# A change to a kernel

A Trainium2 kernel in raw Bass. Each change is traced through the code before it is run; then its result is given, and at the end why.

## The inputs

The reference program's inputs, by name, type and shape:

~~~text
L0_attn_x: float32 [8, 512, 128]
L0_attn_W1q: float32 [128, 128]
L0_attn_b1q: float32 [128]
L0_attn_W2q: float32 [128, 128]
L0_attn_b2q: float32 [128]
L0_attn_W1k: float32 [128, 128]
L0_attn_b1k: float32 [128]
L0_attn_W2k: float32 [128, 128]
L0_attn_b2k: float32 [128]
L0_attn_W1v: float32 [128, 128]
L0_attn_b1v: float32 [128]
L0_attn_W2v: float32 [128, 128]
L0_attn_b2v: float32 [128]
L0_attn_ln_w: float32 [128]
L0_attn_ln_b: float32 [128]
L0_ffn_w_gate: float32 [352, 128]
L0_ffn_w_up: float32 [352, 128]
L0_ffn_w_down: float32 [128, 352]
L1_attn_Wq: float32 [128, 1024]
L1_attn_bq: float32 [1024]
L1_attn_Wk: float32 [128, 64]
L1_attn_bk: float32 [64]
L1_attn_Wv: float32 [128, 64]
L1_attn_bv: float32 [64]
L1_attn_Wo: float32 [1024, 128]
L1_attn_bo: float32 [128]
L1_ffn_Wg: float32 [128, 8]
L1_ffn_bg: float32 [8]
L1_ffn_W1: float32 [8, 128, 512]
L1_ffn_b1: float32 [8, 512]
L1_ffn_W2: float32 [8, 512, 128]
L1_ffn_b2: float32 [8, 128]
~~~

## The kernel

This version passes the check below. Parts that the changes do not touch are left out, as marked.

~~~python
from contextlib import ExitStack
import numpy as np
import concourse.bass as bass
from concourse import mybir
F32 = mybir.dt.float32
F32R = mybir.dt.float32r
U32 = mybir.dt.uint32
ALU = mybir.AluOpType
ACT = mybir.ActivationFunctionType
X = mybir.AxisListType.X
P = 128
EPS = 1e-5
BLOCK = 16
FP4_MAX = 6.0
class Ring:
    def __init__(self, banks, order, base=None):
# ... lines 17 to 22 left out
    def at(self, name):
        bank, before = self.place[name]
        return bank, self.base(bank) + before
class Links:
    def __init__(self, engine, semaphore, base):
        self.engine, self.semaphore, self.base, self.count = engine, semaphore, base, 0
    def __call__(self, instruction, between=lambda: None):
        instruction.then_inc(self.semaphore, 1)
        self.count += 1
        value = self.base + self.count
        value = value if isinstance(value, int) else self.engine.snap(self.engine.to_reg(value))
        between()
        self.engine.wait_ge(self.semaphore, value)
def two_layers(nc, a, out):
    NB, S, D = a["L0_attn_x"].shape
    TT = S // P
    I0 = a["L0_ffn_w_gate"].shape[0]
    DK = a["L1_attn_Wk"].shape[1]
    H = a["L1_attn_Wq"].shape[1] // DK
    E = a["L1_ffn_Wg"].shape[1]
    HID = a["L1_ffn_W1"].shape[2]
    HC = HID // P
    IC = -(-I0 // P)
    IW = [min(P, I0 - P * c) for c in range(IC)]
    NBI, NBD = I0 // BLOCK, D // BLOCK
    SCALE0 = 1.0 / float(np.sqrt(np.float32(D * 256)))
    SCALE1 = 1.0 / float(np.sqrt(DK))
    assert (D, DK, TT, HC) == (P, 64, 4, 4) and H % 4 == 0
    ATT = H * TT
    STEPS = ATT + E * HC
    LAG = 3
    WIDE = 2
    PARTS = 4
    HEADS = 4
    LEAD = 3
    RAW = 6
# ... lines 59 to 72 stand in the diff
        return ("o", *divmod(k, TT)) if k < ATT else ("ye", *divmod(k - ATT, HC))
    def step_of(kind, n, c):
# ... lines 75 to 84 stand in the diff
        if LEAD < ahead <= H and c == 0:
            uses.append(("mx", ahead - 1, TT - 1))
        if ahead < H:
# ... lines 88 to 100 stand in the diff
            7: [("s0", j) for j in range(TT)], 9: ["o0"], 13: ["xqt"], 15: [("g0", i) for i in range(TT)],
            17: [("u0", 0)], 19: [("u0", 1), ("ht", 0)], 21: [("dn", 0), ("u0", 2), ("ht", 1)],
            23: [("dn", 1), ("u0", 3), ("ht", 2)], 25: [("dn", 2), ("ht", 3)], 27: [("dn", 3)],
        }.get(s, [])
    def pe_order(first, last):
        order = []
        for k in range(STEPS):
            order += small_uses(k)
            if k == TURN_AT and not first:
                order.append("yt")
# ... lines 111 to 121 stand in the diff
                                    for which in ((True, False), (False, False), (False, True)))
    wide_order = []
    for k in range(STEPS + LAG):
        if k >= LAG and job(k - LAG)[2] == 0:
            wide_order.append(job(k - LAG)[:2])
    OUTB = 2
    per_row_out = Ring(OUTB, wide_order).total
    scratch_g = nc.dram_tensor("gates_scratch", [E, S], F32, kind="Internal").ap()
    scratch_s = nc.dram_tensor("sums_scratch", [GROUP, S], F32, kind="Internal").ap()
    scratch_r = nc.dram_tensor("inverse_scratch", [GROUP, S], F32, kind="Internal").ap()
    ctx = ExitStack()
    with ctx:
        def sb(name, shape, dt=F32):
            return ctx.enter_context(nc.sbuf_tensor(name, shape, dt))
        def sem(name):
            return ctx.enter_context(nc.semaphore(name))
        w1_h, w1_l = sb("w1_h", [P, E, HID], F32R), sb("w1_l", [P, E, HID], F32R)
        w2_h, w2_l = sb("w2_h", [P, E * HC, P], F32R), sb("w2_l", [P, E * HC, P], F32R)
        wq_h, wq_l = sb("wq_h", [P, H, 2, DK], F32R), sb("wq_l", [P, H, 2, DK], F32R)
        wk_h, wk_l = sb("wk_h", [P, 2, DK], F32R), sb("wk_l", [P, 2, DK], F32R)
        wv_h, wv_l = sb("wv_h", [P, DK], F32R), sb("wv_l", [P, DK], F32R)
        wg_h, wg_l = sb("wg_h", [P, E], F32R), sb("wg_l", [P, E], F32R)
        wo = sb("wo", [P, H // 2, P])
        w0 = sb("w0", [P, 6, P])
        wg0, wu0 = sb("wg0", [P, I0]), sb("wu0", [P, I0])
        wd0 = sb("wd0", [P, IC, P])
        b0 = sb("b0", [P, 5])
        b2v_row, lnw_row, lnb_row = sb("b2v_row", [P, P]), sb("lnw_row", [P, P]), sb("lnb_row", [P, P])
        bq, bk = sb("bq", [P, H]), sb("bk", [P, 1])
        bv_row, bg_row = sb("bv_row", [P, DK]), sb("bg_row", [P, E])
        bo = sb("bo", [P, 1])
        b1, b2 = sb("b1", [P, E * HC]), sb("b2", [E, P])
        ident, causal = sb("ident", [P, P]), sb("causal", [P, P])
        earlier = sb("earlier", [P, E, E])
        ARENA = 7
        at = nc.sbuf_base + (-nc.sbuf_base) % 64
# ... lines 158 to 162 left out
        hid0, s0t, sg = over("hid0", [P, 3, S], 1), over("s0t", [P, TT, S], 1), over("sg", [P, TT, I0], 1)
# ... lines 164 to 172 left out
        x_h, x_l = sb("x_h", [P, S], F32R), sb("x_l", [P, S], F32R)
        next_h, next_l = over("next_h", [P, S], 0, F32R), over("next_l", [P, S], 6, F32R)
        k_hl, k_h1 = sb("k_hl", [P, S], F32R), sb("k_h1", [P, S], F32R)
        vf = t1[:, 0:TT * DK].rearrange("p (i d) -> p i d", i=TT)
        v_h, v_l = sb("v_h", [P, TT, P], F32R), sb("v_l", [P, TT, P], F32R)
        wide = sb("wide", [P, WIDE, S])
# ... lines 179 to 186 left out
        gp = sb("gp", [P, TT, E])
        gsel = sb("gsel", [P, TT, E])
        gcmp, geq = (t[:, 0:TT * E * E].rearrange("p (j o) -> p j o", o=E) for t in (t1, t2))
        gs = sb("gs", [P, 4, TT])
        gate_t = sb("gate_t", [E, S])
        prod = sb("prod", [P, S])
# ... lines 193 to 199 stand in the diff
        small_free = [sem(f"small_free{i}") for i in range(SMALL)]
        first_full, wide_full = sem("first_full"), sem("wide_full")
        lo_done, second_done = sem("lo_done"), sem("second_done")
        out_free = [sem(f"out_free{i}") for i in range(OUTB)]
        v_done = sem("v_done")
        k_rounded, xh_done, x_copied = sem("k_rounded"), sem("xh_done"), sem("x_copied")
        qh_done = sem("qh_done")
        m_loaded = [sem(f"m_loaded{i}") for i in range(2)]
        sums_stored, sums_loaded = sem("sums_stored"), sem("sums_loaded")
        inverted, inverse_stored = sem("inverted"), sem("inverse_stored")
        inv_loaded = [sem(f"inv_loaded{i}") for i in range(2)]
        normed = sem("normed")
        logits_ready, gate_exp = sem("logits_ready"), sem("gate_exp")
        gates_done, gates_stored = sem("gates_done"), sem("gates_stored")
        gate_loaded = [sem(f"gate_loaded{i}") for i in range(2)]
        y_ready, stored = sem("y_ready"), sem("stored")
        x1_done, x1_kept = sem("x1_done"), sem("x1_kept")
        x0_done, xq_done = sem("x0_done"), sem("xq_done")
# ... lines 218 to 224 stand in the diff
            pieces.append(("wq", n))
        for e in range(E):
            pieces += [("w1", e), ("w2", e)]
        w1_dram, w2_dram = a["L1_ffn_W1"], a["L1_ffn_W2"]
        def piece_source(kind, n):
            if kind == "wq":
                return a["L1_attn_Wq"][:, n * 512:(n + 1) * 512]
            if kind == "w1":
                return w1_dram[n]
            return w2_dram[n].rearrange("(c p) f -> p c f", p=P)
        def copies(w):
            return [w[..., d, :] for d in range(2)]
        def piece_parts(kind, n):
            if kind == "wq":
                return [copies(t[:, 8 * n:8 * n + 8]) for t in (wq_h, wq_l)]
            if kind == "w1":
                return [w1_h[:, n, :]], [w1_l[:, n, :]]
            return [[t[:, HC * n:HC * n + HC, :].rearrange("p c f -> p (c f)")] for t in (w2_h, w2_l)]
        def piece_staged(kind, n):
            src = staged(n)
            return src.rearrange("p (h d) -> p h d", d=DK) if kind == "wq" else src
# ... lines 246 to 253 stand in the diff
            i, before = ring.at(name)
            eng.wait_ge(free[i], before + 1)
        ring_end = Ring(SMALL, ["yt"], lambda i: ring_before.total[i] + first_row[i] + (NB - 2) * per_row[i]
                        + last_row[i])
        block = ctx.enter_context(nc.Block())
# ... lines 259 to 263 left out
        def rings(b, first, last):
            base = lambda i: ring_before.total[i] + (0 if first else b * per_row[i] + first_row[i] - per_row[i])
            return Ring(SMALL, pe_order(first, last), base), out_ring(b)
        def steps_before(b, first, k):
            return b * STEPS + (max(k, 0) if first else k)
        def out_ring(b):
# ... lines 270 to 302 stand in the diff
                dst = staged(n)
                if kind == "w2":
                    dst = dst.rearrange("p (c f) -> p c f", c=HC)
                sp.dma_start(dst, piece_source(kind, i)).then_inc(w_big[n % RAW], 16)
            class held:
                @staticmethod
                def wait_ge(semaphore, value):
                    value = value if isinstance(value, int) else sp.snap(sp.to_reg(value))
                    sp.wait_ge(ones_set, 2)
                    sp.wait_ge(semaphore, value)
            def store_m(ring, g):
                read_out(held, small_free, ring, ("mt", g))
                sp.dma_start(q_lm[DK:DK + 1, (2 * g) % HEADS:(2 * g) % HEADS + 2, :].bitcast(F32),
                             mrow[:, g % 2, :].bitcast(F32)).then_inc(m_loaded[g % 2], 16)
            def store_out(ring, b):
                read_out(held, small_free, ring, "yt")
                sp.dma_start(out[b].rearrange("(i p) d -> p i d", p=P), prod[:].rearrange("p (i d) -> p i d", i=TT))\
                  .then_inc(stored, 16)
            store_m(ring_before, 0)
            def row(b, first, last):
# ... lines 323 to 332 left out
                for k in range(STEPS):
                    h, c = divmod(k, TT)
                    for use in small_uses(k) + ([] if last else begin_uses(k)):
                        if use[0] == "mt":
                            store_m(ring, use[1])
                        if use == "gt":
                            for i in range(2):
                                held.wait_ge(gate_loaded[i], b * (E // 2) * 16)
                            read_out(held, small_free, ring, "gt")
                            sp.dma_start(scratch_g, gate_t[:]).then_inc(gates_stored, 16)
# ... lines 343 to 376 left out
                    if k == TURN_AT and not last:
                        held.wait_ge(x1_kept, b + 1)
                        sp.dma_start(xin[:], a["L0_attn_x"][b + 1].rearrange("(i p) d -> p i d", p=P))\
                          .then_inc(x_loaded, 16)
            rows_of(sp, row)
            store_out(ring_end, NB - 1)
            sp.wait_ge(stored, NB * 16)
        @block.gpsimd
        def _(pool):
            pool.memset(stage_gate, 0.0).then_inc(ones_set, 1)
            pool.memset(stage_up, 0.0).then_inc(ones_set, 1)
# ... lines 388 to 391 left out
            pool.affine_select(out=ident[:], in_=ident[:], compare_op=ALU.not_equal, fill=1.0, base=0,
                               pattern=[[-1, P]], channel_multiplier=1).then_inc(consts, 1)
            pool.affine_select(out=causal[:], in_=causal[:], compare_op=ALU.is_ge, fill=0.0, base=0,
                               pattern=[[1, P]], channel_multiplier=-1).then_inc(consts, 1)
            pool.affine_select(out=earlier[:], in_=earlier[:], compare_op=ALU.is_gt, fill=0.0, base=0,
# ... lines 397 to 402 stand in the diff
                    pool.tensor_tensor(part_l[:, k % PARTS, :], wide[:, k % WIDE, :],
                                       part_h[:, k % PARTS, :].bitcast(F32), ALU.subtract).then_inc(lo_done, 1)
# ... lines 405 to 411 stand in the diff
                then(ps_small[i]).then_inc(small_free[i], 1)
            def l0(ring, s):
                if s == 2:
                    drain(ring, "x0t", lambda ps: act.activation(x0t[:], ps[:], ACT.Identity))
                if s == 4:
                    for j, name in enumerate(("hq", "hk", "hv")):
                        drain(ring, name, lambda ps: act.activation(hid0[:, j, :], ps[:], ACT.Gelu, bias=b0[:, j:j + 1]))
                if s == 10:
                    drain(ring, "o0", lambda ps: act.activation(v0[:], ps[:].rearrange("p (i d) -> p i d", i=TT),
                                                                ACT.Identity))
                if s == 14:
                    drain(ring, "xqt", lambda ps: act.activation(xqt[:], ps[:], ACT.Identity))
                if s == 16:
                    for i in range(TT):
                        drain(ring, ("g0", i), lambda ps: act.activation(sg[:, i, :], ps[:, 0:I0], ACT.Silu))
                if s in (20, 22, 24, 26):
                    i = (s - 20) // 2
                    if i >= 2:
                        slot, m = ring.at(("dn", i - 2))
                        act.wait_ge(small_full[slot], m + 1)
                    last = IW[-1]
                    def out_of(ps):
                        act.activation(hqt[:, i % 2, 0:IC - 1, :],
                                       ps[:, 0:(IC - 1) * P].rearrange("p (c t) -> p c t", c=IC - 1), ACT.Identity)
                        return act.activation(hqt[0:last, i % 2, IC - 1, :], ps[0:last, (IC - 1) * P:IC * P],
                                              ACT.Identity)
                    drain(ring, ("ht", i), out_of)
            def round_q(ring, n, h, used):
                i, m = ring.at(("q", h))
                act.wait_ge(small_full[i], m + 1)
                act.wait_ge(first_full, used)
                act.activation(q_hh[:, h % HEADS, :], ps_small[i][:], ACT.Identity, bias=bq[:, h:h + 1])\
# ... lines 444 to 460 stand in the diff
            def split(n):
                kind, i = pieces[n]
                act.wait_ge(w_big[n % RAW], (n // RAW + 1) * 16)
# ... lines 464 to 474 stand in the diff
                    if n < 2:
                        w = (wg0, wu0)[n][:, P * c:P * c + IW[c]]
                        ps = ps_small[i][:, 0:IW[c]]
# ... lines 478 to 488 stand in the diff
            def row(b, first, last):
                ring, ring_out = rings(b, first, last)
                for k in range(STEPS):
                    h, c = divmod(k, TT)
                    kind, n, m = job(k)
                    act.wait_ge(first_full, b * STEPS + k + 1)
                    act.wait_ge(second_done, steps_before(b, first, k - PARTS + 1))
                    act.wait_ge(lo_done, steps_before(b, first, k - WIDE + 1))
                    for dst in (part_h[:, k % PARTS, :], wide[:, k % WIDE, :]):
                        if kind == "o":
                            ins = act.activation(dst, ps_first[k % 2][:], ACT.Exp, scale=SCALE1)
                        else:
# ... lines 501 to 513 stand in the diff
                        act.activation(gp[:], gp[:], ACT.Exp).then_inc(gate_exp, 1)
                    if c == TT - 1 and 1 <= h <= H:
                        o = h - 1
                        i, _ = ring_out.at(("o", o))
                        act.wait_ge(second_done, b * STEPS + step_of("o", o, TT))
                        act.wait_ge(normed, b * H + max(o - RAW + 1, 0))
                        act.activation(raw[:, o % RAW, :], ps_out[i][:], ACT.Identity)\
                           .then_inc(out_free[i], 1)
                    if k == WO_AT[0]:
                        drain(ring, ("wo", 0), lambda ps: act.activation(yacc[:], ps[:], ACT.Identity, bias=bo[:, 0:1]))
            rows_of(act, row)
        @block.vector
        def _(dve):
            def fp4(link, src, dst, blocks, last, tags=(None, None, None)):
                n = blocks * BLOCK
                v = lambda t: t.rearrange("p (b k) -> p b k", k=BLOCK)
                wide_ = lambda t: t.unsqueeze(2).to_broadcast([P, blocks, BLOCK])
                peak, scale, inverse = qs[:, 0, 0:blocks], qs[:, 1, 0:blocks], qs[:, 2, 0:blocks]
                link(dve.tensor_reduce(peak, v(src), X, ALU.max, apply_absolute_value=True))
                link(dve.tensor_scalar(scale, peak, 1.0 / FP4_MAX, 1e-12, ALU.mult, ALU.max))
                link(dve.reciprocal(inverse, scale))
                link(dve.tensor_scalar(inverse, inverse, 1.0 - 2.0 ** -22, None, ALU.mult))
                if tags[0] is not None:
                    yield tags[0]
                link(dve.tensor_tensor(v(t1[:, 0:n]), v(src), wide_(inverse), ALU.mult))
                link(dve.tensor_scalar(t2[:, 0:n].bitcast(U32), t1[:, 0:n].bitcast(U32), 0x7F800000, None,
                                       ALU.bitwise_and))
                if tags[1] is not None:
                    yield tags[1]
                link(dve.tensor_scalar(t2[:, 0:n], t2[:, 0:n], 1.0, 1.5 * 2.0 ** 22, ALU.max, ALU.mult))
                link(dve.tensor_tensor(t1[:, 0:n], t1[:, 0:n], t2[:, 0:n], ALU.add))
                link(dve.tensor_tensor(t1[:, 0:n], t1[:, 0:n], t2[:, 0:n], ALU.subtract))
                if tags[2] is not None:
                    yield tags[2]
                last(dve.tensor_tensor(v(dst), v(t1[:, 0:n]), wide_(scale), ALU.mult))
            def norm(link, dst, src, last, tag):
                for i in range(TT):
                    ins = dve.bn_stats(stats[:, i, :], src[:, i, :])
                link(ins, lambda: dve.wait_ge(consts, 5))
                for i in range(TT):
                    ins = dve.bn_aggr(mv[:, i, :], stats[:, i, :])
# ... lines 555 to 568 left out
                for i in range(TT):
                    ins = dve.tensor_scalar(dst[:, i, :], src[:, i, :], mv[:, i, 0:1], rs[:, 1, i:i + 1],
                                            ALU.subtract, ALU.mult)
                last(ins)
            def l0(ring, n, link):
                def full(name):
                    i, m = ring.at(name)
                    dve.wait_ge(small_full[i], m + 1)
# ... lines 577 to 581 left out
                yield from norm(link, xn, xin, lambda ins: ins.then_inc(x0_done, 1), 0)
                yield 2
                dve.wait_ge(x0_done, n + 1)
                quantise = fp4(link, xn[:].rearrange("p i d -> p (i d)"), xq[:], TT * NBD,
                               lambda ins: ins.then_inc(xq_done, 1), (2, 4, 8))
# ... lines 587 to 590 left out
                for j, name in enumerate(("qt", "kt")):
                    ps, free, _ = full(name)
                    dve.tensor_scalar(qk0[:, j, :], ps[:], b0[:, 3 + j:4 + j], None, ALU.add).then_inc(free, 1)
                ps, free, _ = full("v0")
# ... lines 595 to 597 left out
                for j in range(TT):
                    ps, free, _ = full(("s0", j))
                    last = dve.scalar_tensor_tensor(s0t[:, j, P * j:P * j + P], ps[:, P * j:P * j + P],
# ... lines 601 to 616 left out
                def down(i):
                    ps, free, m = full(("dn", i))
                    dve.tensor_tensor(xin[:, i, :], xin[:, i, :], ps[:, 0:P], ALU.add).then_inc(free, 1)
                for i in range(TT):
# ... lines 621 to 627 left out
                    dve.tensor_tensor(sg[:, i, :], sg[:, i, :], ps[:, 0:I0], ALU.mult).then_inc(free, 1)
                    dve.wait_ge(free, m)
                    yield from fp4(link, sg[:, i, :], sg[:, i, :], NBI, lambda ins: ins.then_inc(hq_done, 1),
# ... lines 631 to 636 left out
                yield from norm(link, xn, xin, lambda ins: ins.then_inc(x1_done, 1), 28)
            def lo_q(ring, n, h):
                i, m = ring.at(("q", h))
                dve.wait_ge(qh_done, n * H + h + 1)
                dve.scalar_tensor_tensor(q_lm[0:DK, h % HEADS, :], ps_small[i][0:DK, :], bq[0:DK, h:h + 1],
                                         q_hh[0:DK, h % HEADS, :].bitcast(F32), ALU.add, ALU.subtract)\
                   .then_inc(small_free[i], 1)
            def maximum(ring, h, j):
                i, m = ring.at(("mx", h, j))
                dve.wait_ge(small_full[i], m + 1)
                col = TT * (h % 2) + j
                dve.tensor_reduce(mneg[:, (h // 2) % 2, col:col + 1], ps_small[i][:], X, ALU.max, negate=True)\
                   .then_inc(small_free[i], 1)
            def copy_m(ring, n, g):
                i, m = ring.at(("mt", g))
                dve.wait_ge(small_full[i], m + 1)
                dve.wait_ge(m_loaded[g % 2], (n * (H // 4) + g // 2) * 16)
                dve.tensor_copy(mrow[:, g % 2, :], ps_small[i][0:2 * TT, 0:P]).then_inc(small_free[i], 1)
# ... lines 655 to 667 stand in the diff
                    if use == "v":
                        i, m = ring.at("v")
                        dve.wait_ge(small_full[i], m + 1)
                        dve.tensor_tensor(vf, ps_small[i][:, 0:TT * DK].rearrange("p (i d) -> p i d", i=TT),
                                          bv_row[:].unsqueeze(1).to_broadcast([P, TT, DK]), ALU.add)\
                           .then_inc(small_free[i], 1)
                        dve.wait_ge(small_free[i], m + 1)
                        link(dve.tensor_copy(v_h[:, :, 0:DK], vf))
                        dve.tensor_tensor(v_l[:, :, 0:DK], vf, v_h[:, :, 0:DK].bitcast(F32), ALU.subtract)\
                           .then_inc(v_done, 1)
                    if use[0] == "q":
                        lo_q(ring, n, use[1])
                    if use[0] == "mx":
# ... lines 681 to 712 stand in the diff
            read_out(dve, small_free, ring_before, "xt")
            assert link.count == N_BEGIN_LINKS
            def turned(ring, b):
                i, m = ring.at("yt")
                dve.wait_ge(small_full[i], m + 1)
                dve.wait_ge(x1_kept, b + 1)
                dve.tensor_tensor(prod[:].rearrange("p (i d) -> p i d", i=TT),
                                  ps_small[i][:].rearrange("p (i d) -> p i d", i=TT), x1[:], ALU.add)\
                   .then_inc(small_free[i], 1)
            def row(b, first, last):
                ring, ring_out = rings(b, first, last)
                link = Links(dve, dve_l1, b * N_L1_LINKS + N_BEGIN_LINKS)
                link0 = Links(dve, dve_l0, (b + 1) * N_L0_LINKS)
                dve.wait_ge(first_full, b * STEPS)
                dve.tensor_copy(x_h[:], next_h[:])
                dve.tensor_copy(x_l[:], next_l[:]).then_inc(x_copied, 1)
                over_e = lambda t: t.unsqueeze(2).to_broadcast([P, TT, E])
                def logits():
                    i, n = ring.at("gl")
                    dve.wait_ge(small_full[i], n + 1)
# ... lines 733 to 737 left out
                    dve.tensor_tensor(gp[:], gp[:], over_e(gs[:, 0, :]), ALU.subtract).then_inc(logits_ready, 1)
                def gates():
# ... lines 740 to 744 left out
                    for i in range(TT):
# ... lines 746 to 748 left out
                        last = dve.tensor_tensor(geq[:, E * i:E * i + E, :], other, this, ALU.is_equal)
# ... lines 750 to 764 left out
                def copy_gates():
                    i, n = ring.at("gt")
                    dve.wait_ge(small_full[i], n + 1)
                    dve.wait_ge(gates_stored, b * 16)
                    dve.tensor_copy(gate_t[:], ps_small[i][0:E, :]).then_inc(small_free[i], 1)
                def add_expert(link, ring_out, b, e):
                    i, n = ring_out.at(("ye", e))
                    dve.wait_ge(second_done, b * STEPS + step_of("ye", e, HC - 1) + 1)
                    dve.wait_ge(gate_loaded[e % 2], (b * (E // 2) + e // 2 + 1) * 16)
# ... lines 774 to 783 left out
                def finish(b):
                    add_expert(Links(dve, dve_last, b), out_ring(b), b, E - 1)
                    dve.tensor_tensor(acc[:], acc[:], yacc[:], ALU.add).then_inc(y_ready, 1)
                cuts, gate_cuts = l0(ring, b + 1, link0), gates()
                if not last:
                    next(cuts)
                for k in range(STEPS):
# ... lines 791 to 822 left out
                    if k in NORM_AT:
                        o = NORM_AT.index(k)
                        dve.wait_ge(inv_loaded[o % 2], (b * (H // 2) + o // 2 + 1) * 16)
                        if o == H // 2:
                            i, n = ring.at(("wo", 0))
                            dve.wait_ge(small_full[i], n + 1)
                        dve.tensor_tensor(on[DK * (o % 2):DK * (o % 2) + DK, (o // 2) % (H // 4), :],
                                          raw[0:DK, o % RAW, :], inv[0:DK, o % 2, :], ALU.mult).then_inc(normed, 1)
                    if k == WO_AT[1]:
                        i, n = ring.at(("wo", 1))
                        dve.wait_ge(small_full[i], n + 1)
                        read_out(dve, small_free, ring, ("wo", 0))
                        dve.tensor_tensor(yacc[:], yacc[:], ps_small[i][:], ALU.add).then_inc(small_free[i], 1)
# ... lines 836 to 844 left out
        def _(pe):
            def into(ring, name, fill):
                i, n = ring.at(name)
                pe.wait_ge(small_free[i], n)
                fill(ps_small[i]).then_inc(small_full[i], 1)
# ... lines 850 to 857 left out
            def l0(ring, n, s):
# ... lines 859 to 922 left out
            def query(ring, h, x_hi, x_lo):
                into(ring, ("q", h), lambda ps: three(ps[:], twice(wq_h[:, h]), twice(wq_l[:, h]), x_hi[:], x_lo[:]))
# ... lines 925 to 931 left out
            def by_token(x_hi, x_lo, w_h, w_l, n):
                def fill(ps):
                    for i in range(TT):
                        t = slice(P * i, P * i + P)
                        last = three(ps[:, n * i:n * i + n], x_hi[:, t], x_lo[:, t], w_h[:], w_l[:])
                    return last
                return fill
# ... lines 939 to 959 left out
            def second(b, k):
                kind, h, c = job(k)
# ... lines 962 to 972 left out
            def row(b, is_first, is_last):
                ring, ring_out = rings(b, is_first, is_last)
                def first(k):
                    pe.wait_ge(wide_full, steps_before(b, is_first, k - 1))
                    ps = ps_first[k % 2][:]
                    kind, h, c = job(k)
# ... lines 979 to 990 left out
                def project(half):
                    pe.wait_ge(normed, b * H + (half + 1) * (H // 2))
                    def fill(ps):
                        for g in range(H // 4):
                            last = pe.matmul(ps[:], wo[:, half * (H // 4) + g, :], on[:, g, :], start=(g == 0),
                                             stop=(half == 0 and g == H // 4 - 1))
                        if half:
                            last = pe.matmul(ps[:], b2[:], gate_t[:], start=False, stop=True)
                        return last
                    into(ring, ("wo", half), fill)
                def turn_gates(ps):
                    pe.wait_ge(gates_done, b + 1)
                    for i in range(TT):
                        last = pe.transpose(ps[0:E, P * i:P * i + P], gsel[:, i, :], ident[:])
                    return last
                for k in range(STEPS):
                    first(k)
                    if k < LAG and not is_first:
                        second(b - 1, STEPS + k - LAG)
# ... lines 1010 to 1023 stand in the diff
                        turn_output(ring, b - 1)
                    if k in WO_AT:
                        project(WO_AT.index(k))
# ... lines 1027 to 1041 stand in the diff
                        into(ring_before, ("wt", n, c),
                             lambda ps: pe.transpose(ps[:, 0:IW[c]], stage[0:IW[c], P * c:P * c + P],
                                                     ident[0:IW[c], 0:IW[c]]))
# ... lines 1045 to 1053 stand in the diff
            begun(ring_before, 0)
            rows_of(pe, row)
            turn_output(ring_end, NB - 1)
_OUT = ((8, 512, 128), "float32")
def kernel(**inputs):
# ... lines 1059 to 1062 left out
    laid = {name: _np.asarray(x) for name, x in inputs.items()}
    bq = laid["L1_attn_bq"].reshape(16, 64).T
    laid["L1_attn_bq"] = _np.concatenate([bq, bq], 0)
    bk = laid["L1_attn_bk"].reshape(64, 1)
    laid["L1_attn_bk"] = _np.concatenate([bk, bk], 0)
    laid["L1_ffn_b1"] = laid["L1_ffn_b1"].reshape(8 * 4, 128).T
# ... lines 1069 to 1079 left out
~~~

## The check

Each version is built for the chip and then run in the instruction-level simulator with its race detector on. The run must end, and the outputs must be finite and agree with the reference within bounds. A version can fail by a data race, a semaphore race, a deadlock, NaN or inf, wrong values, a read of memory that it has not written, or a refusal by the build. The simulator fills memory that was never written with NaN and refuses most reads of bytes that still belong to an earlier tile.

## Change 1, to the kernel above

~~~diff
--- before.py
+++ after.py
@@ -59,14 +59,12 @@
     GROUP = 4
     WO_AT = [ATT - 3 * TT + 2, ATT + 22]
     NORM_AT = [TT * (GROUP * (o // GROUP) + 7 + (o % GROUP) // 2) + 1 + 2 * (o % 2) for o in range(H)]
-    L0_AT = {1: 13, 2: 14, 3: 16, 4: 17, 5: 19, 7: 22, 9: 25, 10: 26, 13: 28, 14: 29, 15: 31, 16: 32}
-    for s in range(17, 29, 2):
-        L0_AT[s] = 34 + 2 * (s - 17)
-        L0_AT[s + 1] = L0_AT[s] + 1
+    L0_AT = {1: 16, 2: 17, 3: 18, 4: 18, 5: 20, 7: 23, 9: 26, 10: 27, 13: 28, 14: 29, 15: 31, 16: 31,
+             17: 33, 19: 38, 20: 39, 21: 43, 22: 44, 23: 48, 24: 49, 25: 53, 26: 54, 27: 56}
     L0_SLOTS = 29
-    L0_DVE = [9, 10, 11, 12, 14, 15, 17, 20, 23, 24, 27, 28, 29, 30, 31, 32] \
-        + [k for i in range(TT) for k in (35 + 4 * i, 36 + 4 * i, 37 + 4 * i)] + [51, 55, 56, 57, 58]
-    GATE_STEPS = [5, 6, 7, 8]
+    L0_DVE = [10, 12, 13, 15, 17, 18, 19, 21, 24, 25, 28, 29, 30, 31, 32, 33] \
+        + [k for i in range(TT) for k in (34 + 5 * i, 35 + 5 * i, 37 + 5 * i)] + [54, 57, 58, 59, 60]
+    GATE_STEPS = [6, 7, 9, 11]
     TURN_AT = 5
     GATES_AT = 20
     def job(k):
@@ -75,10 +73,8 @@
         return (TT if kind == "o" else HC) * n + c + (0 if kind == "o" else ATT)
     ADD_AT = {step_of("ye", e, HC - 1) + LAG + 1: e for e in range(E)}
     assert max(ADD_AT) - STEPS < TURN_AT
-    BEGIN_AT = {ATT + 2: "xt", ATT + 4: "k", ATT + 6: "v"}
-    for h in range(LEAD):
-        BEGIN_AT[ATT + 8 + 4 * h] = ("q", h)
-    BEGIN_AT[ATT + 22] = ("mt", 0)
+    BEGIN_AT = {ATT + 2: "xt", ATT + 5: "k", ATT + 8: ("q", 0), ATT + 10: "v", ATT + 12: ("q", 1),
+                ATT + 14: ("q", 2), ATT + 25: ("mt", 0)}
     def small_uses(k):
         (h, c), uses = divmod(k, TT), []
         ahead = h + LEAD
@@ -88,13 +84,13 @@
             uses.append(("q", ahead) if c == 0 else ("mx", ahead, c - 1))
         if c == 1 and h % 2 == 1 and h < H - 1:
             uses.append(("mt", (h + 1) // 2))
-        return uses + {1: ["gl"], 11: ["gt"]}.get(k, [])
+        return uses + {1: ["gl"], 12: ["gt"]}.get(k, [])
     def begin_uses(k):
         uses = [BEGIN_AT[k]] if k in BEGIN_AT else []
-        h, j = divmod(k - ATT - 10, TT)
+        h, j = divmod(k - ATT - 16, TT)
         return uses + ([("mx", h, j)] if 0 <= h < LEAD else [])
-    def l0_piece(k):
-        return next((s for s, at in L0_AT.items() if at == k), None)
+    def l0_pieces(k):
+        return [s for s, at in L0_AT.items() if at == k]
     def l0_uses(s):
         return {
             1: ["x0t"], 3: ["hq", "hk", "hv"], 5: ["qt", "kt", "v0"],
@@ -111,11 +107,14 @@
             if k in WO_AT:
                 order.append(("wo", WO_AT.index(k)))
             if not last:
-                order += l0_uses(l0_piece(k)) + begin_uses(k)
+                order += [u for s in l0_pieces(k) for u in l0_uses(s)] + begin_uses(k)
         return order
     SMALL = 4
-    setup_uses = [("wt", n, c) for n in range(3) for c in range(IC)]
-    before_uses = setup_uses + [u for s in range(L0_SLOTS) for u in l0_uses(s)] \
+    SPLIT_AT = 8
+    TURN_WEIGHT = {3: 0, 5: 1, 9: 2}
+    def weight_uses(s):
+        return [("wt", TURN_WEIGHT[s], c) for c in range(IC)] if s in TURN_WEIGHT else []
+    before_uses = [u for s in range(L0_SLOTS) for u in l0_uses(s) + weight_uses(s)] \
         + [u for k in range(STEPS) for u in begin_uses(k)]
     ring_before = Ring(SMALL, before_uses)
     first_row, per_row, last_row = (Ring(SMALL, pe_order(*which)).total
@@ -193,7 +192,7 @@
         bank = [ctx.enter_context(nc.psum_tensor(f"bank{i}", [P, S], F32)) for i in range(8)]
         ps_small, ps_first, ps_out = bank[0:SMALL], bank[4:6], bank[6:8]
         w_small, w_big, x_loaded = sem("w_small"), [sem(f"w_big{i}") for i in range(RAW)], sem("x_loaded")
-        w_fp4 = sem("w_fp4")
+        w_fp4, w_l0 = [sem(f"w_fp4_{i}") for i in range(3)], sem("w_l0")
         consts, ones_set = sem("consts"), sem("ones_set")
         split_h, split_l = sem("split_h"), sem("split_l")
         small_full = [sem(f"small_full{i}") for i in range(SMALL)]
@@ -218,7 +217,7 @@
         hq_done = sem("hq_done")
         wt_done, wq_done = sem("wt_done"), sem("wq_done")
         dve_l1, dve_l0, dve_set, dve_last = sem("dve_l1"), sem("dve_l0"), sem("dve_set"), sem("dve_last")
-        N_SMALL = 24
+        N_EARLY, N_SMALL = 14, 11
         N_BEGIN_LINKS, N_L1_LINKS, N_L0_LINKS = 1, 19, 91
         pieces = []
         for n in range(2):
@@ -246,8 +245,7 @@
         def staged(n):
             return raw[:, n % RAW, :]
         stage_k, stage_v, stage_g = acc[:, 0:DK], acc[:, DK:2 * DK], acc[:, 2 * DK:2 * DK + E]
-        stage_gate = sg[:, 0:2, :].rearrange("p a n -> p (a n)")[:, 0:IC * P]
-        stage_up = sg[:, 2:4, :].rearrange("p a n -> p (a n)")[:, 0:IC * P]
+        stage_gate, stage_up = wide[:, 0, 0:IC * P], wide[:, 1, 0:IC * P]
         stage_down = on[:, 0, 0:I0]
         fp4_stages = [(stage_gate, IC * NBD), (stage_up, IC * NBD), (stage_down, NBI)]
         def read_out(eng, free, ring, name):
@@ -270,33 +268,23 @@
             return Ring(OUTB, wide_order, lambda i: b * per_row_out[i])
         @block.sync
         def _(sp):
-            def small(dst, src):
-                sp.dma_start(dst, src).then_inc(w_small, 16)
+            def early(dst, src):
+                sp.dma_start(dst, src).then_inc(w_l0, 16)
             sp.dma_start(xin[:], a["L0_attn_x"][0].rearrange("(i p) d -> p i d", p=P)).then_inc(x_loaded, 16)
             sp.wait_ge(ones_set, 2)
-            for stage, src in ((stage_gate, a["L0_ffn_w_gate"]), (stage_up, a["L0_ffn_w_up"])):
+            for n, (stage, src) in enumerate(((stage_gate, a["L0_ffn_w_gate"]), (stage_up, a["L0_ffn_w_up"]))):
                 full = P * (IC - 1)
                 sp.dma_start(stage[:, 0:full].rearrange("p (c k) -> p c k", c=IC - 1),
-                             src[0:full, :].rearrange("(c p) k -> p c k", p=P)).then_inc(w_fp4, 16)
-                sp.dma_start(stage[0:IW[-1], full:], src[full:, :]).then_inc(w_fp4, 16)
-            sp.dma_start(stage_down, a["L0_ffn_w_down"]).then_inc(w_fp4, 16)
-            for n, w in enumerate(("W1q", "W1k", "W1v", "W2q", "W2k", "W2v")):
-                small(w0[:, n, :], a["L0_attn_" + w])
-            for n, w in enumerate(("b1q", "b1k", "b1v", "b2q", "b2k")):
-                small(b0[:, n:n + 1], a["L0_attn_" + w].rearrange("(p o) -> p o", o=1))
-            for t, w in ((b2v_row, "L0_attn_b2v"), (lnw_row, "L0_attn_ln_w"), (lnb_row, "L0_attn_ln_b"),
-                         (bv_row, "L1_attn_bv"), (bg_row, "L1_ffn_bg")):
-                small(t[:], a[w].partition_broadcast(P))
-            small(stage_k, a["L1_attn_Wk"])
-            small(stage_v, a["L1_attn_Wv"])
-            small(stage_g, a["L1_ffn_Wg"])
-            small(bo[:], a["L1_attn_bo"].rearrange("(p o) -> p o", o=1))
-            small(b2[:], a["L1_ffn_b2"])
-            small(b1[:], a["L1_ffn_b1"])
-            small(wo[:], a["L1_attn_Wo"].rearrange("(g p) f -> p g f", p=P))
-            small(bq[:], a["L1_attn_bq"])
-            assert 6 + 5 + 5 + 8 == N_SMALL
-            sp.dma_start(bk[:], a["L1_attn_bk"]).then_inc(w_small, 16)
+                             src[0:full, :].rearrange("(c p) k -> p c k", p=P)).then_inc(w_fp4[n], 16)
+                sp.dma_start(stage[0:IW[-1], full:], src[full:, :]).then_inc(w_fp4[n], 16)
+                for c, w in (((0, "W1q"), (1, "W1k"), (2, "W1v")), ((3, "W2q"), (4, "W2k"), (5, "W2v")))[n]:
+                    early(w0[:, c, :], a["L0_attn_" + w])
+                if n == 0:
+                    for c, w in enumerate(("b1q", "b1k", "b1v", "b2q", "b2k")):
+                        early(b0[:, c:c + 1], a["L0_attn_" + w].rearrange("(p o) -> p o", o=1))
+            for t, w in ((b2v_row, "L0_attn_b2v"), (lnw_row, "L0_attn_ln_w"), (lnb_row, "L0_attn_ln_b")):
+                early(t[:], a[w].partition_broadcast(P))
+            sp.dma_start(stage_down, a["L0_ffn_w_down"]).then_inc(w_fp4[2], 16)
             for n, (kind, i) in enumerate(pieces):
                 if n >= RAW:
                     sp.wait_ge(split_l, n - RAW + 1)
@@ -397,6 +385,16 @@
                                pattern=[[1, E], [-1, E]], channel_multiplier=0).then_inc(consts, 1)
             pool.memset(v_h[:, :, DK:].bitcast(F32), 1.0).then_inc(consts, 1)
             pool.memset(v_l[:, :, DK:].bitcast(F32), 0.0).then_inc(consts, 1)
+            pool.wait_ge(split_h, 1)
+            for hi, lo in zip(copies(wk_h), copies(wk_l)):
+                pool.tensor_tensor(lo, stage_k, hi.bitcast(F32), ALU.subtract)
+            pool.tensor_tensor(wv_l[:], stage_v, wv_h[:].bitcast(F32), ALU.subtract)
+            pool.tensor_tensor(wg_l[:], stage_g, wg_h[:].bitcast(F32), ALU.subtract)
+            for n, (kind, i) in enumerate(pieces):
+                pool.wait_ge(split_h, n + 2)
+                for hi, lo in zip(*piece_parts(kind, i)):
+                    ins = pool.tensor_tensor(lo, piece_staged(kind, n), hi.bitcast(F32), ALU.subtract)
+                ins.then_inc(split_l, 1)
             def row(b, first, last):
                 for k in range(STEPS):
                     pool.wait_ge(wide_full, b * STEPS + k + 1)
@@ -405,7 +403,19 @@
             rows_of(pool, row)
         @block.scalar
         def _(act):
-            act.wait_ge(w_small, (N_SMALL + 1) * 16)
+            def small(dst, src):
+                act.dma_start(dst, src).then_inc(w_small, 16)
+            small(stage_k, a["L1_attn_Wk"])
+            small(stage_v, a["L1_attn_Wv"])
+            small(stage_g, a["L1_ffn_Wg"])
+            for t, w in ((bv_row, "L1_attn_bv"), (bg_row, "L1_ffn_bg")):
+                small(t[:], a[w].partition_broadcast(P))
+            small(bo[:], a["L1_attn_bo"].rearrange("(p o) -> p o", o=1))
+            small(b2[:], a["L1_ffn_b2"])
+            small(b1[:], a["L1_ffn_b1"])
+            small(wo[:], a["L1_attn_Wo"].rearrange("(g p) f -> p g f", p=P))
+            small(bq[:], a["L1_attn_bq"])
+            small(bk[:], a["L1_attn_bk"])
             def drain(ring, name, then):
                 i, n = ring.at(name)
                 act.wait_ge(small_full[i], n + 1)
@@ -444,17 +454,10 @@
                    .then_inc(qh_done, 1)
             def begin(ring, n, k):
                 for use in begin_uses(k):
-                    if use == "xt":
-                        i, m = ring.at("xt")
-                        act.wait_ge(small_full[i], m + 1)
-                        act.wait_ge(x_copied, n)
-                        act.activation(next_h[:], ps_small[i][:], ACT.Identity).then_inc(xh_done, 1)
                     if use == "k":
                         i, m = ring.at("k")
                         act.wait_ge(small_full[i], m + 1)
                         act.activation(k_hl[:], ps_small[i][:], ACT.Identity, bias=bk[:, 0:1])\
-                           .then_inc(k_rounded, 1)
-                        act.activation(k_h1[0:DK, :], ps_small[i][0:DK, :], ACT.Identity, bias=bk[0:DK, 0:1])\
                            .then_inc(k_rounded, 1)
                     if use[0] == "q":
                         round_q(ring, n, use[1], (n - 1) * STEPS + ATT if ring is not ring_before else 0)
@@ -464,11 +467,7 @@
                 for hi in piece_parts(kind, i)[0]:
                     last = act.activation(hi, piece_staged(kind, n), ACT.Identity)
                 last.then_inc(split_h, 1)
-            for wk in copies(wk_h):
-                act.activation(wk, stage_k, ACT.Identity)
-            act.activation(wv_h[:], stage_v, ACT.Identity)
-            act.activation(wg_h[:], stage_g, ACT.Identity).then_inc(split_h, 1)
-            for n in range(3):
+            def turned_weight(n):
                 for c in range(IC):
                     i, k = ring_before.at(("wt", n, c))
                     act.wait_ge(small_full[i], k + 1)
@@ -478,11 +477,20 @@
                     else:
                         w, ps = wd0[0:IW[c], c, :], ps_small[i][0:IW[c], 0:P]
                     act.activation(w, ps, ACT.Identity).then_inc(small_free[i], 1)
-            for s in range(max(L0_SLOTS, len(pieces))):
-                if s < len(pieces):
-                    split(s)
-                if s < L0_SLOTS:
-                    l0(ring_before, s)
+            for s in range(L0_SLOTS):
+                if s == 4:
+                    act.wait_ge(w_l0, N_EARLY * 16)
+                l0(ring_before, s)
+                if s - 1 in TURN_WEIGHT:
+                    turned_weight(TURN_WEIGHT[s - 1])
+                if s == SPLIT_AT:
+                    act.wait_ge(w_small, N_SMALL * 16)
+                    for wk in copies(wk_h):
+                        act.activation(wk, stage_k, ACT.Identity)
+                    act.activation(wv_h[:], stage_v, ACT.Identity)
+                    act.activation(wg_h[:], stage_g, ACT.Identity).then_inc(split_h, 1)
+                if 0 <= s - SPLIT_AT < len(pieces):
+                    split(s - SPLIT_AT)
             act.wait_ge(split_l, len(pieces))
             for k in range(STEPS):
                 begin(ring_before, 0, k)
@@ -501,13 +509,13 @@
                             ins = act.activation(dst, ps_first[k % 2][:], ACT.Gelu_apprx_tanh,
                                                  bias=b1[:, HC * n + m:HC * n + m + 1])
                     ins.then_inc(wide_full, 1)
-                    if not last:
-                        l0(ring, l0_piece(k))
                     for use in small_uses(k):
                         if use[0] == "q":
                             o = use[1] - HEADS
                             round_q(ring, b, use[1], b * STEPS + (step_of("o", o, TT) if o >= 0 else 0))
                     if not last:
+                        for s in l0_pieces(k):
+                            l0(ring, s)
                         begin(ring, b + 1, k)
                     if k == 4:
                         act.wait_ge(logits_ready, b + 1)
@@ -655,13 +663,16 @@
             def begin(ring, n, k, link):
                 for use in begin_uses(k):
                     if use == "xt":
-                        i, _ = ring.at("xt")
+                        i, m = ring.at("xt")
+                        dve.wait_ge(small_full[i], m + 1)
+                        dve.tensor_copy(next_h[:], ps_small[i][:]).then_inc(xh_done, 1)
                         dve.wait_ge(xh_done, n + 1)
                         dve.tensor_tensor(next_l[:], ps_small[i][:], next_h[:].bitcast(F32), ALU.subtract)\
                            .then_inc(small_free[i], 1)
                     if use == "k":
                         i, _ = ring.at("k")
-                        dve.wait_ge(k_rounded, 2 * n + 2)
+                        dve.wait_ge(k_rounded, n + 1)
+                        dve.tensor_scalar(k_h1[0:DK, :], ps_small[i][0:DK, :], bk[0:DK, 0:1], None, ALU.add)
                         dve.scalar_tensor_tensor(k_hl[DK:, :], ps_small[i][DK:, :], bk[DK:, 0:1],
                                                  k_hl[DK:, :].bitcast(F32), ALU.add, ALU.subtract)\
                            .then_inc(small_free[i], 1)
@@ -681,32 +692,20 @@
                         maximum(ring, use[1], use[2])
                     if use[0] == "mt":
                         copy_m(ring, n, use[1])
-            def split(n):
-                dve.wait_ge(split_h, n + 2)
-                for hi, lo in zip(*piece_parts(*pieces[n])):
-                    last = dve.tensor_tensor(lo, piece_staged(pieces[n][0], n), hi.bitcast(F32), ALU.subtract)
-                last.then_inc(split_l, 1)
             link = Links(dve, dve_set, 0)
             link(dve.memset(k_h1[DK:DK + 1, :].bitcast(F32), 1.0))
-            dve.wait_ge(w_fp4, 5 * 16)
-            for stage, blocks in fp4_stages:
-                for _ in fp4(link, stage, stage, blocks, lambda ins: ins.then_inc(wq_done, 1)):
-                    pass
-            dve.wait_ge(split_h, 1)
-            for hi, lo in zip(copies(wk_h), copies(wk_l)):
-                dve.tensor_tensor(lo, stage_k, hi.bitcast(F32), ALU.subtract)
-            dve.tensor_tensor(wv_l[:], stage_v, wv_h[:].bitcast(F32), ALU.subtract)
-            link(dve.tensor_tensor(wg_l[:], stage_g, wg_h[:].bitcast(F32), ALU.subtract))
-            dve.wait_ge(consts, 5)
-            link = Links(dve, dve_l0, 0)
-            cuts = l0(ring_before, 0, link)
+            link0 = Links(dve, dve_l0, 0)
+            cuts = l0(ring_before, 0, link0)
             tag = next(cuts)
-            for s in range(max(L0_SLOTS, len(pieces))):
-                if s < len(pieces):
-                    split(s)
+            for s in range(L0_SLOTS):
                 while tag == s:
                     tag = next(cuts, None)
-            assert link.count == N_L0_LINKS, link.count
+                for n in {0: (0, 1), 8: (2,)}.get(s, ()):
+                    stage, blocks = fp4_stages[n]
+                    dve.wait_ge(w_fp4[n], (2, 2, 1)[n] * 16)
+                    for _ in fp4(link, stage, stage, blocks, lambda ins: ins.then_inc(wq_done, 1)):
+                        pass
+            assert link0.count == N_L0_LINKS, link0.count
             link = Links(dve, dve_l1, 0)
             for k in range(STEPS):
                 begin(ring_before, 0, k, link)
@@ -1010,14 +1009,17 @@
                     for use in small_uses(k):
                         if use[0] == "q":
                             if use[1] == LEAD:
-                                pe.wait_ge(x_copied, b + 1)
-                            query(ring, use[1], x_h, x_l)
+                                query(ring, use[1], next_h, next_l)
+                            else:
+                                if use[1] == LEAD + 1:
+                                    pe.wait_ge(x_copied, b + 1)
+                                query(ring, use[1], x_h, x_l)
                         elif use[0] == "mx":
                             scores_for_maximum(ring, b, use[1], use[2])
                         elif use[0] == "mt":
                             turn_maxima(ring, use[1])
                         elif use == "gl":
-                            into(ring, "gl", by_token(x_h, x_l, wg_h, wg_l, E))
+                            into(ring, "gl", by_token(next_h, next_l, wg_h, wg_l, E))
                         else:
                             into(ring, "gt", turn_gates)
                     if k == TURN_AT and not is_first:
@@ -1027,15 +1029,16 @@
                     if k >= LAG:
                         second(b, k - LAG)
                     if not is_last:
-                        l0(ring, b + 1, l0_piece(k))
+                        for s in l0_pieces(k):
+                            l0(ring, b + 1, s)
                         begin(ring, b + 1, k)
                 if not is_last:
                     begun(ring, b + 1)
                 else:
                     for k in range(STEPS - LAG, STEPS):
                         second(b, k)
-            pe.wait_ge(consts, 1)
-            for n, (stage, _) in enumerate(fp4_stages):
+            def turn_weight(n):
+                stage = fp4_stages[n][0]
                 pe.wait_ge(wq_done, n + 1)
                 for c in range(IC):
                     if n < 2:
@@ -1045,9 +1048,14 @@
                     else:
                         into(ring_before, ("wt", n, c),
                              lambda ps: pe.transpose(ps[0:IW[c], 0:P], stage[:, P * c:P * c + IW[c]], ident[:]))
-            pe.wait_ge(w_small, (N_SMALL + 1) * 16)
+            pe.wait_ge(consts, 1)
             for s in range(L0_SLOTS):
+                if s == 3:
+                    pe.wait_ge(w_l0, N_EARLY * 16)
                 l0(ring_before, 0, s)
+                if s in TURN_WEIGHT:
+                    turn_weight(TURN_WEIGHT[s])
+            pe.wait_ge(w_small, N_SMALL * 16)
             pe.wait_ge(split_l, len(pieces))
             for k in range(STEPS):
                 begin(ring_before, 0, k)
~~~

### Trace

1. Hunks in order.
- Schedule: `L0_AT`, `L0_DVE`, `GATE_STEPS` and `BEGIN_AT` move; "gt" goes to k=12 and begin's "mx" to ATT+16; `l0_pieces` returns a list.
- Ring: "wt" uses interleave with l0 at s=3, 5, 9.
- Semaphores: `w_fp4` becomes three, `w_l0` is new, `N_EARLY, N_SMALL = 14, 11`.
- Staging: `stage_gate, stage_up` move from `sg` to `wide`.
- SP loads only layer-0 data; the ACT queue loads the rest into `w_small`.
- Pool takes over the low halves of the weight splits and `split_l`.
- ACT: no "xt", one `k_rounded`, weights turned inside the s loop, l0 after `round_q`.
- DVE: writes `next_h` and `k_h1`; fp4 of the weights runs at s=0 and s=8.
- PE: `query(LEAD)` and "gl" read `next_h`/`next_l`; waits move.

2. DMA counts. Early: 6 matrices, 5 biases, 3 rows = 14, and the waits are `N_EARLY * 16`. Small: 3 stages, 2 rows, then bo, b2, b1, wo, bq, bk = 11, matching `N_SMALL * 16`. `w_fp4` receives 2, 2, 1 DMAs, matching `(2, 2, 1)[n] * 16`. Every wait is for the full total, which the Trainium skill's DMA page requires before data counts as landed. No partial sum is used.

3. Who orders the loaded bytes before DVE, now that its `split_h` wait is gone? `b0` columns 3 and 4 are read after `full("qt")`; PE issues qt at s=5, after its `w_l0` wait at s=3. `bk`, `bv_row`, `bq` are read after PE's `w_small` wait and a `small_full`. ACT waits `w_l0` at s=4 before Gelu uses `b0`, and `w_small` at s=8 before the stages. `causal` and `earlier` are covered by `dve.wait_ge(consts, 5)` inside `norm`. Uses of `lnw_row` are in omitted lines; the printed `norm` output does not apply it.

4. Pool split. ACT writes hi and increments `split_h`; Pool waits 1, then n+2 = 2..19 for 18 pieces. SP reuses `raw[n % 6]` after `split_l >= n-5`, now from Pool. Piece 6 waits for 1, which is piece 0, and Pool was itself behind ACT's read. ACT's `SPLIT_AT` 8 reaches pieces 0..17 at s=8..25, below 29. Could Pool block? Its five consts increments precede `wait_ge(split_h, 1)`, so the s loop can run. wk_l, wv_l, wg_l carry no increment; each Q7 core takes instructions in order, and a later piece completes only when all cores finish, so `split_l` 18 covers them. No Pool instruction reads another's output here. All operands are SBUF; Pool already writes `part_l` by the same subtraction.

5. Aliases. `acc` (stage_k/v/g) is read by Pool and later written by DVE in `add_expert` after `second_done`; PE reaches `second` only after `split_l` 18. `wide` holds weight stages: ACT first writes it in row 0, after it has waited `small_full` for every "wt" transpose. The Pool memsets precede the DMAs by `ones_set`, and DVE follows the DMAs by `w_fp4[n]`.

6. Scratch t1, t2, qs. Is the suspended l0 generator holding them when the weights are quantised? At s=0 the loop drives past tag 0 and stops at `yield 2`, before `quantise` is begun; weights 0 and 1 run there on `link`, separate from `link0`. At s=8 the generator is driven while `tag == 8`, and quantise's last tag is 8, so its final multiply should be done before weight 2. The lines that drive `quantise` are partly omitted, so this closes only as far as the tags show.
In a row, gates use t1 and t2 as `gcmp`, `geq` at 7 and 9, within the gate steps 6, 7, 9, 11. L0 cuts at 10 and 12 are norm; fp4's first t1 write follows its first yield, later than 11. `vf` at 74 follows the last cut at 60.

7. Setup ring. PE: hq, hk, hv, then wt0; ACT drains hq.. at s=4, then `turned_weight(0)` because s-1=3. s=5: qt, kt, v0, wt1; DVE drains at 6 and ACT turns at 6. s=9: o0, wt2; ACT drains o0 at s=10, then wt2. `wq_done` 1 and 2 come from DVE s=0, and 3 from s=8, before PE's s=9. The g0 uses reach the banks of wt2 again through `small_free`, so the weights are written before PE's later reads.

8. `next_h`. DVE now writes it after `small_full` of xt, waits `xh_done` n+1, then subtracts. The removed `x_copied` wait protected DVE's own copy to `x_h`, now earlier on the same engine, with DVE's own `link` waits between it and the write. New readers: PE at k=0 (`query(ring, 3)`) and k=1 ("gl"). What overwrites arena slots 0 and 6 next? The l0 of row b+1 starts with cut 10 on DVE; `logits()` waits `small_full` of gl, and ACT's k=4 step waits `logits_ready`, so logits is placed earlier. Matmuls complete in program order, so the query at k=0 is done too. ACT's l0 writes depend on later PE work. At ATT+2, DVE waits for xt, which PE issues long after k=1. `query(4)` at k=4 waits `x_copied` b+1 before reading `x_h`.

9. k. ACT writes all of `k_hl`, one increment; DVE waits n+1, writes `k_h1[0:DK]` from PSUM plus `bk`, then the low half; `small_free` comes on the last. PE's earlier reads of `k_h1` precede the k matmul. ACT and DVE do not overlap on the bank, since DVE waits for ACT.

10. Row ring of four banks; does moving ACT's l0 behind `round_q` lock?
- k=18: hq, hk, hv are drained by pieces [3, 4] in the same step; k=20's mx needs hq's bank, free by then.
- k=20: mx, q8, qt, kt, v0; k=21: mt needs qt, DVE cut at 21.
- k=23: mx, four s0; k=24: mx needs s0_0 and q9 needs s0_1, DVE cut 24. This needs the cut before DVE's small uses, whose order is omitted; the old 22/23 pair needed it likewise.
- k=31: four g0; k=32: mx and q11 need g0_0 and g0_1. ACT drains g0 at 31, since `16: 31`, so `round_q` at 32 is not ahead of them.
- k=38: u0_1, ht0; ACT 39, DVE 39; q13 at 40 is free to go.
- k=43: mx, dn0, u0_2, ht1; k=44: q14 needs dn0. If `down(0)` is in the first cut of i=2 (44), it is free. Its place is in omitted lines; a second-cut place (45) would block.

11. Producer order. x0t at 16 follows cuts 10..15; ht i at 38, 43, 48, 53 follow cuts 37, 42, 47, 52; dn3 at 56 follows ACT's 54; cuts 54 and 57 follow 53 and 56. Begin: mx(1,3) at ATT+23, mt at ATT+25, last mx at ATT+27 = 91 < 96. `L0_DVE` has 16+12+5 = 33 entries, as before. gt at 12 follows the gate cut at 11.

12. No printed line fails. The riskiest new access is PE reading `next_h`/`next_l` in the row, closed by DVE's `dve.wait_ge(small_full[i], n + 1)` in `logits`. The remaining doubt is the omitted place of `down` and the driving of `quantise`. The forecast is a pass.

Verdict before the run: it passes the check (chance of passing: 77 in 100).

### Result

The version passed the check.

## Why change 1 passed

A near version failed with a data race:

~~~text
PsumBankConflict: PSUM bank conflict (core 0): Activation READ(bank3) and the earlier DVE READ(bank3) both use PSUM bank 3, partitions 0-31, and nothing orders them: the earlier instruction is DVE instruction #177 and engine Activation is only synchronized with DVE instructions through #176.
[cut]
~~~

From that version to this one:

~~~diff
--- before.py
+++ after.py
@@ -671,8 +671,7 @@
                            .then_inc(small_free[i], 1)
                     if use == "k":
-                        i, m = ring.at("k")
-                        dve.wait_ge(small_full[i], m + 1)
+                        i, _ = ring.at("k")
+                        dve.wait_ge(k_rounded, n + 1)
                         dve.tensor_scalar(k_h1[0:DK, :], ps_small[i][0:DK, :], bk[0:DK, 0:1], None, ALU.add)
-                        dve.wait_ge(k_rounded, n + 1)
                         dve.scalar_tensor_tensor(k_hl[DK:, :], ps_small[i][DK:, :], bk[DK:, 0:1],
                                                  k_hl[DK:, :].bitcast(F32), ALU.add, ALU.subtract)\
~~~

The place that the near version broke is use "k", where two engines read one PSUM bank. ACT reads all of `ps_small[i]` into `k_hl` and increments `k_rounded`. The change moves the `k_h1` write from ACT to DVE, so DVE now reads partitions 0 to 63 of the same bank for it.

In the passing version `dve.wait_ge(k_rounded, n + 1)` stands before that `tensor_scalar`, so both DVE reads follow the finished ACT read. The count fits: ACT now increments `k_rounded` once per row.

In the near version DVE waited only for `small_full` before the `tensor_scalar`, and `k_rounded` came after it. The same PE increment releases ACT, so nothing ordered the two reads. The message reports this as a conflict of an Activation READ and a DVE READ in bank 3, partitions 0-31. DVE #177 is likely the `tensor_scalar`, and the Activation likely the `k_hl` one; the message names no source lines.

The rule comes from the message and from the Trainium skill's PSUM page: two engines must not touch one bank and quadrant together, and ScalarE and VectorE reads collided in every measured execute. The near version is likely to do harm on a chip (not run). Before the change ACT made both reads, and DVE waited for `2 * n + 2`.

The trace in hindsight. The forecast was right. Step 9 decided it: "ACT and DVE do not overlap on the bank, since DVE waits for ACT", which is the line the near version had misplaced. Step 12 ranked the `next_h` read as riskiest instead.

Step 1 is false in "SP loads only layer-0 data" and "the ACT queue loads the rest": SP still loads the 18 layer-1 pieces through `piece_source`, and ACT loads 11 small tensors.

Steps 3, 6, 8 and 10 leaned on left-out lines. The pass settles, for the simulator, that neither the place of `down` nor the DVE order at 24 blocks, and that driving `quantise` at s=8 does not spoil weight 2.

To carry over. When a PSUM read moves from one engine to another, check that the new read and the other engine's read of that bank and quadrant are ordered, whichever comes first, not merely both behind the producer's full signal; two reads conflict too.
